# A change to a kernel

A Trainium2 kernel in Tile. Each change is traced through the code before it is run; then its result is given, and at the end why.

## The inputs

The reference program's inputs, by name, type and shape:

~~~text
x: float32 [6250, 256]
src: int32 [200000]
dst: int32 [200000]
edge_attr_128: float32 [200000, 128]
L0_gnn_W_edge: float32 [128, 256]
L0_gnn_b_edge: float32 [256]
L0_gnn_W1: float32 [256, 256]
L0_gnn_b1: float32 [256]
L0_gnn_W2: float32 [256, 256]
L0_gnn_b2: float32 [256]
L0_gnn_eps: float32 []
L0_gnn_gamma: float32 [256]
L0_gnn_beta: float32 [256]
L1_gnn_W: float32 [4, 256, 64]
L1_gnn_att: float32 [4, 128]
~~~

## The kernel

This version passes the check below. Parts that the changes do not touch are left out, as marked.

~~~python
from contextlib import ExitStack
import concourse.bass as bass
import concourse.tile as tile
from concourse import mybir
F32 = mybir.dt.float32
F32R = mybir.dt.float32r
BF16 = mybir.dt.bfloat16
I32 = mybir.dt.int32
AF = mybir.ActivationFunctionType
OP = mybir.AluOpType
AX = mybir.AxisListType
ET = mybir.EngineType
ds = bass.ds
PSUM = bass.MemoryType.PSUM
DRAM = bass.MemoryType.DRAM
P = 128
S = 14
D = 256
H = 4
F = 64
ZW = H * (F + 1)
ZR = ZW + H
WX = D + 2 * H + 1
EW = 3 * H // 2 + 1
LN_EPS = 1e-5
BN_EPS = 1e-5
SLOPE = 0.01
NEG = -1000.0
BIG = 1e30
# ... lines 30 to 36 stand in the diff
XTB = 4
FIRST = 384
CH = 512
IN_RANGE = "the value is an id of a node, which the kinds of inputs bound"
def dram_view(ap, offset, dims):
    return bass.AP(tensor=ap.tensor, offset=ap.offset + offset, ap=dims)
def group_starts(nsub):
    return list(range(0, nsub, S)) + [nsub]
def gnn(ctx, tc, io, N, E):
    nc = tc.nc
    NSUB = -(-E // P)
    gs = group_starts(NSUB)
    G = len(gs) - 1
    KT = max(1, sum(t >= NSUB - 24 for t in gs[1:-1]))
    GU = NSUB // S
    GB = min(XB_FROM, G)
    NB = -(-N // P)
    NW = (NB + 1) * P
# ... lines 55 to 59 left out
    const = ctx.enter_context(tc.tile_pool(name="const", bufs=1))
    dram = ctx.enter_context(tc.tile_pool(name="dram", bufs=1, space=DRAM))
# ... lines 62 to 66 left out
    dl_tab = dram.tile([NSUB, P], BF16, name="dl_tab")
    nc.scalar.preload_act_table_set("natural_log_exp_and_others")
    src_sb = const.tile([P, NSUB], I32, name="src_sb")
# ... lines 70 to 79 left out
    ident = consts[:, :P]
# ... lines 81 to 100 left out
    dloc = const.tile([P, NSUB], F32, name="dloc")
    pen_f = const.tile([P, NSUB + 1], F32, name="pen_f")
# ... lines 103 to 108 left out
    def minus_first(out, dst_i, firsts):
        k = firsts.shape[1]
        w = dst_i.shape[1]
# ... lines 112 to 120 left out
    def order(r, pool):
        c0, c1, _ = parts[r]
# ... lines 123 to 133 left out
    w1_sb = const.tile([P, 2, D], F32, name="w1_sb")
    w2_sb = const.tile([P, 2, D], F32, name="w2_sb")
    cols = const.tile([P, 4, 2], F32, name="cols")
    b1_c, b2_c, ga_c, bt_c = (cols[:, i, :] for i in range(4))
# ... lines 138 to 148 left out
    keep0 = const.tile([P, G], F32, name="keep0")
# ... lines 150 to 156 left out
    def load_rest():
        if G > 1:
            nc.sync.dma_start(src_sb[:, n0:], io["src_p"][:, n0:])
        nc.scalar.dma_start(w1_sb, io["W1"].rearrange("(k p) f -> p k f", p=P))
        nc.scalar.dma_start(w2_sb, io["W2"].rearrange("(k p) f -> p k f", p=P))
        nc.scalar.dma_start(cols, io["cols"].rearrange("p (a c) -> p a c", c=2))
        nc.scalar.dma_start(ope, io["eps"].partition_broadcast(P))
    def places_rest():
# ... lines 165 to 174 left out
        nc.vector.memset(keep0, 0.0)
        if G > 1:
            nc.vector.tensor_tensor(keep0[:, :G - 1], last[:, :G - 1], first[:, 1:], op=OP.is_equal)
        nc.vector.tensor_tensor(whole0, last, first, op=OP.is_equal)
        nc.vector.tensor_mul(whole0, whole0, keep0)
        nc.vector.tensor_sub(nbs, last, first)
        nc.vector.tensor_scalar(span_i, nbs[:1], float(P - 1), 0.0, op0=OP.min, op1=OP.max)
        nc.vector.memset(nbs, float(N))
        if G > 1:
            nc.vector.tensor_copy(nbs[:, :G - 1], first[:, 1:])
        nc.vector.tensor_sub(nbs, nbs, first)
        nc.vector.tensor_scalar(rnb, nbs, 1.0, None, op0=OP.max)
        nc.vector.reciprocal(rnb, rnb)
    def tables(psum, wk):
        nc.vector.memset(negs, -BIG)
        nc.vector.tensor_scalar(gout, gf_i[:1, :G], float(N - P), None, op0=OP.min)
        nc.vector.tensor_copy(oidx, fpart[:, G - KT:])
        v0 = 2 * len(parts)
        dg = wk.tile([P, G], F32, tag="hw", name="dg")
        if G > 1:
            nc.vector.tensor_sub(dg[:, :G - 1], first[:, 1:], first[:, :G - 1])
            nc.vector.tensor_scalar(dg[:, :G - 1], dg[:, :G - 1], float(P), None, op0=OP.is_gt)
            nc.vector.tensor_reduce(vio[:, v0:v0 + 1], dg[:, :G - 1], axis=AX.X, op=OP.max)
        if G > KT:
            nc.vector.tensor_scalar(vio[:, v0 + 1:v0 + 2], first[:, G - KT - 1:G - KT], float(N - P), None,
                                    op0=OP.is_gt)
        nc.vector.tensor_scalar(vio[:, v0 + 2:v0 + 3], first[:, G - 1:], float(N - P), None, op0=OP.is_lt)
        nc.vector.tensor_scalar(dg[:, :G], nbs, float(P), None, op0=OP.is_gt)
        nc.vector.tensor_reduce(vio[:, v0 + 3:v0 + 4], dg[:, :G], axis=AX.X, op=OP.max)
        vsum = wk.tile([P, 1], F32, tag="vsum", name="vsum")
        nc.vector.tensor_reduce(vsum, vio, axis=AX.X, op=OP.add)
        nc.sync.dma_start(wc[:, :, :D], io["W_h"].rearrange("(k p) f -> p k f", p=P))
        att = wk.tile([P, 2, D], F32, tag="tt", name="att", bufs=1)
# ... lines 208 to 214 stand in the diff
                nc.vector.tensor_reduce(wc[:, k, D + a * H:D + (a + 1) * H],
                                        ws.rearrange("p (h f) -> p h f", h=H), axis=AX.X, op=OP.add)
        yield
        ones_m = wk.tile([P, P], F32, tag="mk", name="ones_m")
        nc.vector.memset(ones_m, 1.0 / D)
        nc.vector.memset(wc[:, :, WX - 1:], 1.0 / D)
        pm = psum.tile([P, WX - 1], F32, tag="pt", name="pm")
        for k in range(2):
            nc.tensor.matmul(pm, ones_m, wc[:, k, :WX - 1], start=(k == 0), stop=(k == 1))
        yield
        for k in range(2):
            nc.vector.tensor_sub(wc[:, k, :WX - 1], wc[:, k, :WX - 1], pm)
        pv = psum.tile([1, 1], F32, tag="pt", name="pv")
        nc.tensor.matmul(pv, vsum, ones_m[:, :1], start=True, stop=True)
        yield
        tf = wk.tile([1, 1], F32, tag="vsum", name="tf")
        nc.vector.tensor_scalar(tf, pv, 0.0, None, op0=OP.is_gt)
        nc.vector.tensor_copy(trips, tf)
    def break_columns():
        h = NSUB // 2
        for c0, c1 in ((1, h), (h, NSUB)):
            nc.vector.tensor_tensor(pen_f[:, c0:c1], dloc[:, c0:c1], dloc[:, c0 - 1:c1 - 1], op=OP.not_equal)
            nc.vector.tensor_scalar(pen_f[:, c0:c1], pen_f[:, c0:c1], -BIG, None, op0=OP.mult)
            yield
        nc.vector.memset(pen_f[:, :GU * S].rearrange("p (g s) -> p g s", s=S)[:, :, 0], -BIG)
        for g in range(GU, G):
            nc.vector.memset(pen_f[:, gs[g]:gs[g] + 1], -BIG)
        nc.vector.memset(pen_f[:, NSUB:], -BIG)
    def break_rows(psum, wk):
        gi = wk.tile([P, 2], I32, tag="gi", name="gi", bufs=1)
        nc.vector.memset(gi, -(1 << 20))
        nc.sync.dma_start(gi[:G, :1], io["gfl"][:G].unsqueeze(1))
        if G > 1:
            nc.sync.dma_start(gi[1:G, 1:], io["gfl"][G:2 * G - 1].unsqueeze(1))
        fl = wk.tile([P, 2, G], F32, tag="fl", name="fl", bufs=1)
        whole = dloc[:, :GU * S].rearrange("p (g s) -> p g s", s=S)
        for c, e in ((0, 0), (1, S - 1)):
            nc.vector.tensor_copy(fl[:, c, :GU], whole[:, :, e])
            for g in range(GU, G):
                t = gs[g] if c == 0 else gs[g + 1] - 1
                nc.vector.tensor_copy(fl[:, c, g:g + 1], dloc[:, t:t + 1])
        pr = psum.tile([P, 2, P], F32, tag="pt", name="pr")
        for c in range(2):
            nc.tensor.transpose(pr[:G, c, :], fl[:, c, :], ident)
        yield
        gf2 = wk.tile([P, 2], F32, tag="gf2", name="gf2", bufs=1)
        nc.vector.tensor_copy(gf2, gi)
        fx = wk.tile([P, P + 1], F32, tag="fx", name="fx", bufs=1)
        lx = wk.tile([P, P + 1], F32, tag="lx", name="lx", bufs=1)
        nc.vector.memset(fx[:G, P:], BIG)
        nc.vector.tensor_copy(fx[:G, :P], pr[:G, 0])
        nc.vector.tensor_sub(lx[:G, :1], gf2[:G, 1:], gf2[:G, :1])
        nc.vector.tensor_copy(lx[:G, 1:], pr[:G, 1])
        yield
        pen = wk.tile([P, 3, P + 1], F32, tag="pen", name="pen", bufs=1)
        nc.vector.memset(pen[:G], 0.0)
        nc.vector.tensor_tensor(pen[:G, 0], fx[:G], lx[:G], op=OP.not_equal)
        nc.vector.tensor_tensor(pen[:G, 1, :P], lx[:G, 1:], lx[:G, :P], op=OP.not_equal)
        nc.vector.tensor_tensor(pen[:G, 2, :P], fx[:G, 1:], fx[:G, :P], op=OP.not_equal)
        nc.vector.tensor_scalar(pen[:G], pen[:G], -BIG, None, op0=OP.mult)
        nc.sync.dma_start(pen_tab, pen[:G].rearrange("g a p -> g (a p)"))
    def place_rows(t0, psum, wk):
        w = min(P, NSUB - t0)
        pr = psum.tile([P, P], F32, tag="pt", name="pr2")
        nc.tensor.transpose(pr[:w], dloc[:, t0:t0 + w], ident)
        yield
        yield
        pb = wk.tile([P, P], BF16, tag="pb", name="pb")
        nc.scalar.copy(pb[:w], pr[:w])
        nc.sync.dma_start(dl_tab[t0:t0 + w], pb[:w])
    def rsqrt_steps(out, var, tmp):
        nc.scalar.activation(out, var, AF.Ln, bias=eps_c)
# ... lines 287 to 295 left out
    def weave(*steps):
        todo = list(steps)
        while todo:
            todo = [s_ for s_ in todo if next(s_, True) is None]
    def rsqrt(*args):
        weave(rsqrt_steps(*args))
    def split3(out, v, pool):
        r = pool.tile(list(v.shape), F32, tag="split", name="split_r")
# ... lines 304 to 307 left out
    def rows_of(hw, psum, tag):
        p = psum.tile([P, D], F32, tag=tag, name="rows")
        for k in range(2):
            nc.tensor.transpose(p[:, k * P:(k + 1) * P], hw[:, k], ident)
        return p
    def finish(o, ag, h, rstd, pool):
        for _ in finish_steps(o, ag, h, rstd, pool):
            pass
    def finish_steps(o, ag, h, rstd, pool):
        den = ag[:, :, F]
# ... lines 318 to 322 left out
        nc.vector.tensor_tensor(t.rearrange("p (h f) -> p h f", f=F), ag[:, :, :F],
# ... lines 324 to 332 left out
        next(steps)
# ... lines 334 to 336 left out
        nc.scalar.activation(o, t, AF.Identity, bias=rs[:, 1:], scale=rs[:, :1])
    stage = ExitStack()
    tab = stage.enter_context(tc.tile_pool(name="tab", bufs=1))
    h2T = tab.tile([P, 2, NW], F32, name="h2T")
    eap = stage.enter_context(tc.tile_pool(name="eap", bufs=3))
    cuts = [0] + [min(c0, NB * P) for c0 in range(FIRST, NB * P + CH, CH)]
    if cuts[-1] - cuts[-2] > P:
# ... lines 344 to 376 stand in the diff
            nc.vector.tensor_scalar(mk, iota_r, nbs[:, g:g + 1], None, op0=OP.is_lt)
            pm = pool.tile([P, 2, P], F32, tag="pmk", name="pmk")
            for m in range(2):
                nc.vector.scalar_tensor_tensor(pm[:, m], p2[:, m], 1.0, mk, op0=OP.mult, op1=OP.mult,
                                               accum_out=g_sum[:, m, g:g + 1])
            nc.vector.tensor_scalar(g_mean[:, :, g], g_sum[:, :, g], rnb[:, g:g + 1], None, op0=OP.mult)
            for m in range(2):
                nc.vector.scalar_tensor_tensor(pm[:, m], mk, g_mean[:, m, g:g + 1], pm[:, m],
                                               op0=OP.mult, op1=OP.subtract)
                nc.scalar.activation(pm[:, m], pm[:, m], AF.Square, accum_out=g_sq[:, m, g:g + 1])
        return part
    def edge_messages(early, width, src_cols, ea, pool, gp, pe):
        xg = gp.tile([P, 2, D], F32, tag="xg", name="xg")
# ... lines 390 to 393 left out
        pt = pe.tile([P, 2, D], F32, tag="pe", name="pt")
        if early:
            nc.tensor.matmul(pt[:, :width], ones3, bias3[:, :width], start=True, stop=False)
        for i in range(width):
            nc.tensor.matmul(pt[:, i, :], ea(i), we_sb, start=not early, stop=(not early or i == width - 1))
        tt = pool.tile([P, 2, D], F32, tag="tt", name="tt")
        nc.vector.tensor_add(tt[:, :width], pt[:, :width], xg[:, :width])
        return tt
# ... lines 402 to 404 left out
    def merge(*args):
        for _ in merge_steps(*args):
            pass
    def merge_steps(m, v, s_, m_, q_, n_, total, d):
        w = m_.shape[2]
# ... lines 410 to 421 left out
    def stats_early(pool, wk):
        for k, w in (("es", SE), ("em", SE), ("eq", SE), ("dif", SE)):
# ... lines 424 to 426 left out
        if SG > 0:
# ... lines 428 to 432 left out
            yield from merge_steps(ST["em"][:, :, 0], ST["eq"][:, :, 0], g_sum[:, :, :SG], g_mean[:, :, :SG], g_sq[:, :, :SG],
                  nbs[:, :SG], rn, wk.tile([P, D], F32, tag="dif", name="dif", bufs=1)[:, :2 * SG].rearrange("p (m g) -> p m g", m=2))
            nc.vector.tensor_scalar(ST["es"][:, :, 0], ST["em"][:, :, 0], en[:, :1], None, op0=OP.mult)
        nc.vector.tensor_copy(en[:, SE - G + SG:], nbs[:, SG:])
    def stats_of_groups(mv, mp):
# ... lines 438 to 440 left out
        merge(mean, var, ST["es"], ST["em"], ST["eq"], ST["en"], 1.0 / N, ST["dif"])
        nc.vector.tensor_scalar(var, var, 1.0 / N, 0.0, op0=OP.mult, op1=OP.max)
        nc.vector.tensor_add(mean, mean, b2_c)
    AHEAD = []
    with ExitStack() as st:
        gp = st.enter_context(tc.tile_pool(name="gp", bufs=11))
        ldp = st.enter_context(tc.tile_pool(name="ldp", bufs=1))
# ... lines 448 to 501 stand in the diff
            xw = wk.tile([P, D], F32, tag="xw", name="xw", bufs=3)
            nc.sync.dma_start(xw, io["x"][ds(base, P)])
            return xw
        def first_table():
            b_bc = be_bc.unsqueeze(1).to_broadcast([P, TB, D])
            whole = N // (TB * P) * TB * P
            todo = [(r0, r0 + TB * P, P, TB) for r0 in range(0, whole, TB * P)]
            for r0 in range(whole, N, P):
                todo.append((r0, min(r0 + P, N), min(P, N - r0), 1))
            loaded = []
            for i in range(len(todo) + LEAD):
                if i < len(todo):
                    a0, a1, n, b = todo[i]
                    if wide and i % (LEAD + 1) == 0:
                        xr = pen_f[:, :TB * D].rearrange("p (b d) -> p b d", b=TB)
                    else:
                        xr = gp.tile([P, TB, D], F32, tag="xr", name="xr", bufs=LEAD + (not wide))
                    xr = xr[:n, :b]
                    nc.sync.dma_start(xr, io["x"][a0:a1].rearrange("(p b) d -> p b d", p=n))
                    loaded.append(xr)
                if i >= LEAD:
                    a0, a1, n, b = todo[i - LEAD]
                    xr = loaded.pop(0)
                    nc.vector.tensor_tensor(xr, xr, b_bc[:n, :b], op=OP.add)
                    nc.sync.dma_start(xb_tab[a0:a1].rearrange("(p b) d -> p b d", p=n), xr)
                yield
        def pieces(g):
            t0, t1 = gs[g], gs[g + 1]
            ea_t = eap.tile([P, SP_], F32, tag="ea", name="ea_t")
            cuts = [0, 2, 8, t1 - t0] if g == 0 else [0, t1 - t0]
            for c0, c1 in zip(cuts, cuts[1:]):
                if c1 > c0:
                    nc.sync.dma_start(ea_t[:, c0 * P:c1 * P], io["eaT"][:, (t0 + c0) * P:(t0 + c1) * P])
            for t in range(t0, t1):
                EA[t] = ea_t[:, (t - t0) * P:(t - t0 + 1) * P]
        def ahead():
            c0 = AHEAD[-1][1] if AHEAD else 0
            c1 = max([c for c in cuts if c0 <= c <= c0 + SP_ // 2], default=c0)
            if c1 > c0:
# ... lines 541 to 543 left out
                AHEAD.append((c0, c1, xa))
        def hot(g):
# ... lines 546 to 551 left out
            for i in range(n):
                nc.scalar.activation(oh[:, i], iota_r, AF.Square, bias=dloc[:, gs[g] + i:gs[g] + i + 1], scale=-1.0)
# ... lines 554 to 556 left out
            for c0, c1 in ((0, h), (h, n)):
                if c1 > c0:
                    nc.scalar.activation(oh[:, c0:c1], oh[:, c0:c1].bitcast(F32), AF.Relu, bias=1.0, scale=-2.0)
                yield
        def zeros():
            for c0 in range(0, NW, 640):
                nc.scalar.copy(h2T[:, :, c0:min(c0 + 640, NW)], nil.to_broadcast([P, 2, min(640, NW - c0)]))
                yield
        pairs_ = [(g, j0, min(2, gs[g + 1] - gs[g] - j0)) for g in range(G) for j0 in range(0, gs[g + 1] - gs[g], 2)]
        EA, OH, ACC, XW = {}, {}, {}, {}
        early = stats_early(stat, wk)
        PT, XG, HL = {}, {}, {}
        def fetch(k):
            g, j0, w = pairs_[k]
            XG[k] = gp.tile([P, 2, D], F32, tag="xg", name="xg")
# ... lines 572 to 576 left out
        def features(k):
            g, j0, w = pairs_[k]
            pt = PT[k] = pe.tile([P, 2, D], F32, tag="pe", name="pt")
            if g < GB:
                nc.tensor.matmul(pt[:, :w], ones3, bias3[:, :w], start=True, stop=False)
            for i in range(w):
                nc.tensor.matmul(pt[:, i, :], EA.pop(gs[g] + j0 + i), we_sb, start=not g < GB, stop=(not g < GB or i == w - 1))
        def sums(k):
            g, j0, w = pairs_[k]
            nc.vector.tensor_add(PT[k][:, :w], PT[k][:, :w], XG.pop(k)[:, :w])
# ... lines 587 to 590 left out
        def lower(k):
            g, j0, w = pairs_[k]
            nc.vector.scalar_tensor_tensor(HL[k][:, :w, 1], PT.pop(k)[:, :w], 0.0, HL[k][:, :w, 0].bitcast(F32),
                                           op0=OP.max, op1=OP.subtract)
        def add_up(k):
            g, j0, w = pairs_[k]
            n = gs[g + 1] - gs[g]
            if j0 == 0:
                ACC[g] = pg.tile([P, 2, D], F32, tag="acc", name="acc")
            hl = HL.pop(k)
            for i in range(w):
                nc.tensor.matmul(ACC[g].rearrange("p a d -> p (a d)"), OH[g][:, j0 + i],
                                 hl[:, i].rearrange("p a d -> p (a d)"), start=(j0 + i == 0), stop=(j0 + i == n - 1))
        K = len(pairs_)
        firsts_ = [k for k in range(K) if pairs_[k][1] == 0]
        lasts_ = [k for k in range(K) if k + 1 == K or pairs_[k + 1][1] == 0]
        TG = max(0, min(G - 3, GB + len(parts) + 2))
        with tc.manual_schedule(engines={ET.DVE, ET.PE, ET.Activation, ET.SP}):
            def run(gen):
                for _ in gen:
                    pass
            run(positions(0, ldp))
            pieces(0)
            bias_rows(gp.tile([P, TB * D], F32, tag="xr", name="row", bufs=LEAD + (not wide)))
            run(hot(0))
            load_rest()
            XW[0] = window(0)
            if G > 1:
                pieces(1)
# ... lines 620 to 626 stand in the diff
                features(f)
            def step(queue):
                while queue:
                    if next(queue[0], True) is None:
# ... lines 631 to 651 stand in the diff
                        pieces(g + 2)
                    else:
                        ahead()
                    if g + 1 < G:
                        XW[g + 1] = window(g + 1)
                    if g == GB - 1:
                        while step(rest):
                            pass
                j = k - firsts_[g] if k < K else 99
                if k + LOOK < K:
                    fetch(k + LOOK)
                if k < K:
                    sums(k)
                    upper(k)
                    if 1 <= k:
# ... lines 667 to 679 stand in the diff
                    run(fill)
                elif 2 <= k < 31 and k % 3:
                    next(fill, None)
                if j >= 1 and k >= 3:
# ... lines 684 to 695 stand in the diff
                    step(rest)
                if g >= GB:
                    step(checks)
                if k < K and g == TG and pairs_[k][1] == 0:
                    while step(side):
# ... lines 701 to 717 stand in the diff
    if "h2T" in io:
        nc.sync.dma_start(io["h2T"].rearrange("(k p) n -> p k n", p=P), h2T)
    def middle(h2T, stats, ahead=()):
        with ExitStack() as st:
            mp = st.enter_context(tc.tile_pool(name="mp", bufs=1))
            BB = CH // P
            yp = st.enter_context(tc.tile_pool(name="yp", bufs=2))
            zp = st.enter_context(tc.tile_pool(name="zp", bufs=1))
            sm = st.enter_context(tc.tile_pool(name="sm", bufs=3))
            pz = st.enter_context(tc.tile_pool(name="pz", bufs=4, space=PSUM))
# ... lines 728 to 739 left out
            late = [ci for ci, (c0, c1) in enumerate(cs) if not any(a0 <= c0 and c1 <= a1 for a0, a1, _ in ahead)]
# ... lines 741 to 745 left out
            for ci, (c0, c1) in enumerate(cs):
# ... lines 747 to 749 left out
            def relus(ci, k):
# ... lines 751 to 753 left out
                nc.scalar.activation(M["hn", ci][:, k, :c1 - c0], h2T[:, k, c0:c1], AF.Relu,
                                     bias=sh[:, k:k + 1], scale=sc[:, k:k + 1])
            def add_x(ci):
                c0, c1 = cs[ci]
                hn = M["hn", ci][:, :, :c1 - c0]
                nc.vector.tensor_tensor(hn, hn, M.pop(("xt", ci)), op=OP.add)
# ... lines 760 to 773 left out
            def products(ci):
                c0, c1 = cs[ci]
                hn, sq = M.pop(("hn", ci)), M.pop(("sq", ci))
                qs = M["out", ci] = []
                for b in range((c1 - c0) // P):
                    if b % 2 == 0:
                        qs.append(pz.tile([P, 2, 4 * P], F32, tag="pz", name="q"))
# ... lines 781 to 786 left out
            def tables_out(ci):
                c0, c1 = cs[ci]
                nb = (c1 - c0) // P
                qs = M.pop(("out", ci))
                two = [(q, j, min(2, nb - j)) for j, q in zip(range(0, nb, 2), qs)]
                mm = sm.tile([P, BB, 2], F32, tag="mm", name="mm")
                for q, j, n in two:
# ... lines 794 to 801 left out
                next(steps)
# ... lines 803 to 805 left out
                for q, j, n in two:
# ... lines 807 to 829 left out
            with tc.manual_schedule(engines={ET.DVE, ET.PE, ET.Activation, ET.SP}):
# ... lines 831 to 843 left out
                for i in range(nch + 3):
                    d = iter(tables_out(i - 3)) if 0 <= i - 3 < nch else iter(())
                    at(relus, i, 0)
                    next(d, None)
# ... lines 848 to 854 left out
                    next(d, None)
# ... lines 856 to 858 left out
                    if i in late and todo:
                        load(todo.pop(0))
# ... lines 861 to 864 left out
    rest_.enter_context(tc.manual_schedule(engines={ET.DVE, ET.PE, ET.Activation, ET.SP}))
    middle(h2T, stats_of_groups, AHEAD)
    stage.close()
    with ExitStack() as st:
        one = st.enter_context(tc.tile_pool(name="one2", bufs=1))
        ring = one.tile([P, RING * S, ZR], F32, name="ring")
        ohp = st.enter_context(tc.tile_pool(name="ohp2", bufs=2))
        wk = st.enter_context(tc.tile_pool(name="wk2", bufs=3))
        yp = st.enter_context(tc.tile_pool(name="yp2", bufs=YB))
        ps = st.enter_context(tc.tile_pool(name="ps2", bufs=1, space=PSUM))
        pa = st.enter_context(tc.tile_pool(name="pa2", bufs=2, space=PSUM))
# ... lines 876 to 881 left out
        for i in range(3):
# ... lines 883 to 886 left out
            downs.append(d_)
            ups.append(u_)
        T = {"slot": 0}
# ... lines 890 to 895 left out
        def gather(g):
# ... lines 897 to 900 left out
            for j, t in enumerate(groups(g)):
# ... lines 902 to 905 left out
        def loads(g):
            n = size(g)
            base = nc.values_load(gf_i[:1, g:g + 1], engines=[ET.SP], min_val=0, max_val=N - 1,
                                  skip_runtime_bounds_check_because=IN_RANGE)
# ... lines 910 to 919 left out
        def load_h(g):
            base = nc.values_load(gf_i[:1, g:g + 1], engines=[ET.SP], min_val=0, max_val=N - 1,
                                  skip_runtime_bounds_check_because=IN_RANGE)
            hw = wk.tile([P, 2, P], F32, tag="hw", name="hw2")
# ... lines 924 to 983 left out
        def rows_between(g):
# ... lines 985 to 989 left out
            both = wk.tile([H, 2, P], F32, tag="both", name="both")
# ... lines 991 to 1018 left out
        def weigh(g, j0, w):
            n = size(g)
            if j0 == 0:
                T["acc", g] = pa.tile([P, H, F + 1], F32, tag="acc", name="acc2")
# ... lines 1023 to 1027 left out
                nc.tensor.matmul(T["acc", g].rearrange("p h f -> p (h f)"), T["oh", g][:, j0 + i, :],
                                 y[:, i].rearrange("p h f -> p (h f)"), start=(j0 + i == 0), stop=(j0 + i == n - 1))
        def leave(g):
            acc = T["acc", g]
            px = rows_of(T.pop(("hw", g)), ps, "px")
            if g > 0:
                pcs = wk.tile([1, ZW], F32, tag="pcs", name="pcs")
                nc.scalar.copy(pcs, T.pop(("pc", g - 1)))
            yield
            if g + 1 < G:
                ag = wk.tile([P, H, F + 1], F32, tag="ag2", name="ag2", bufs=2)
                nc.scalar.copy(ag, acc)
            yield
            if g > 0:
                cr = wk.tile([1, H, F + 1], F32, tag="cr", name="cr")
                if g > 1:
                    nc.vector.scalar_tensor_tensor(pcs, T.pop(("cr", g - 1)).rearrange("p h f -> p (h f)"),
                                                   whole0[:1, g - 1:g], pcs, op0=OP.mult, op1=OP.add)
                nc.vector.tensor_tensor(cr, pcs.rearrange("p (h f) -> p h f", f=F + 1),
                                        T.pop(("dm", g)).unsqueeze(2).to_broadcast([1, H, F + 1]), op=OP.mult)
                nc.vector.tensor_add(acc[:1], acc[:1], cr)
                T["cr", g] = cr
            o = wk.tile([P, D], F32, tag="o", name="o")
            steps = finish_steps(o, T.pop(("acc", g)), px, T.pop(("edw", g))[:, EW - 1:], wk)
            next(steps)
            yield
            if g + 1 < G:
                pc = T["pc", g] = ps.tile([1, ZW], F32, tag="pc", name="pc")
                nc.tensor.matmul(pc, ohlast[:, g:g + 1], ag.rearrange("p h f -> p (h f)"), start=True, stop=True)
            next(steps)
            yield
            for _ in steps:
                pass
            if g + KT < G:
                obase = nc.values_load(gout[:1, g:g + 1], engines=[ET.SP], min_val=0, max_val=N - P,
                                       skip_runtime_bounds_check_because="the value is a minimum with the bound")
                nc.sync.dma_start(io["out"][ds(obase, P)], o)
# ... lines 1065 to 1072 left out
        def among(gg):
            return [g for g in gg if 0 <= g < G]
        def summed(i):
            return among([i - 2] if i <= turn else [i - 2, i - 1] if i == turn + 1 else [i - 1])
        def run(gen):
            for _ in gen:
                pass
        def step(queue):
            while queue:
                if next(queue[0], True) is None:
                    return
                queue.pop(0)
        with tc.manual_schedule(engines={ET.DVE, ET.PE, ET.Activation, ET.SP}):
# ... lines 1086 to 1095 left out
            for i in range(G + 2):
                work = summed(i)
                units = [(g, *u) for g in work for u in pairs(g)]
                hots = [onehots(g) for g in summed(i + 1)]
                outs = [leave(g) for g in summed(i - 1) if ("acc", g) in T]
                parts_, spots = iter(()), []
# ... lines 1102 to 1111 left out
                if i + 2 < G:
                    parts_ = dst_parts(i + 2)
                def some(k, parts=True):
                    for _ in range(min(k, len(units))):
                        weigh(*units.pop(0))
                        if parts:
                            next(parts_, None)
                if i == G - 1 and i > turn + 1:
# ... lines 1120 to 1122 left out
                    step(hots)
                    some(2)
                    step(hots)
# ... lines 1126 to 1128 left out
                    step(hots)
                    step(outs)
                    while units or hots:
                        some(1)
                        step(hots)
# ... lines 1134 to 1136 left out
                while out:
# ... lines 1138 to 1149 left out
                step(hots)
                some(1)
                step(outs)
                step(hots)
                some(1)
                step(hots)
# ... lines 1156 to 1159 left out
                step(hots)
                step(outs)
                some(1)
                step(hots)
                some(1)
                while outs:
                    step(outs)
                while units or hots:
                    some(1)
                    step(hots)
                    if len(work) > 1 and not out and len(units) < 4 and ("acc", work[0]) in T:
                        out = [leave(work[0])]
                    step(out)
                for _ in parts_:
                    pass
    rest_.close()
    def blocks(body):
        with ExitStack() as st:
            one = st.enter_context(tc.tile_pool(name="slow", bufs=1))
# ... lines 1179 to 1182 left out
            with tc.For_i(0, NB, 1):
# ... lines 1184 to 1186 left out
                base = nc.values_load(lo_i[:1], engines=[ET.SP, ET.Activation], min_val=0, max_val=N - P,
                                      skip_runtime_bounds_check_because="the value is a minimum with the bound")
                body(lo_f, base)
    def edge_columns(t, lo_f, pool):
        sc_ = pool.tile([P, 1], I32, tag="s_src", name="s_src")
        dc_ = pool.tile([P, 1], I32, tag="s_dst", name="s_dst")
        nc.sync.dma_start(sc_, io["src_p"][:, ds(t, 1)])
        nc.sync.dma_start(dc_, io["dst_p"][:, ds(t, 1)])
# ... lines 1195 to 1200 left out
    def slow_first(h2T, lo_f, base):
        with ExitStack() as st:
            pool = st.enter_context(tc.tile_pool(name="sl0", bufs=1))
            pps = st.enter_context(tc.tile_pool(name="sl0p", bufs=1, space=PSUM))
            tot = pool.tile([P, D], F32, name="tot")
            nc.vector.memset(tot, 0.0)
            with tc.For_i(0, NSUB, 1) as t:
                sc_, oh = edge_columns(t, lo_f, pool)
                ea1 = pool.tile([P, P], F32, name="ea1")
                nc.sync.dma_start(ea1, io["eaT"][:, ds(t * P, P)])
                tt = edge_messages(False, 1, lambda i: sc_, lambda i: ea1, pool, pool, pps)
                nc.vector.tensor_scalar(tt[:, 0], tt[:, 0], 0.0, None, op0=OP.max)
                acc = pps.tile([P, D], F32, name="s_acc")
                nc.tensor.matmul(acc, oh, tt[:, 0], start=True, stop=True)
                nc.vector.tensor_add(tot, tot, acc)
            xw = pool.tile([P, 2, P], F32, name="xw")
            nc.sync.dma_start(xw, io["xT"].rearrange("(k p) n -> p k n", p=P)[:, :, ds(base, P)])
            pT = pps.tile([P, 2, P], F32, tag="pt", name="s_pT")
            for k in range(2):
# ... lines 1220 to 1227 stand in the diff
            pps = st.enter_context(tc.tile_pool(name="sl1p", bufs=1, space=PSUM))
            fp = pool.tile([P, 1], F32, name="s_fp")
            nc.vector.tensor_add(fp, iota_c, lo_f)
            e7w = pool.tile([P, EW], F32, name="s_edw")
            nc.sync.dma_start(e7w, ed_tab[ds(base, P)])
            edw = e7w.bitcast(BF16)[:, :3 * H]
            hw = pool.tile([P, 2, P], F32, name="s_hw2")
            nc.sync.dma_start(hw, hT_tab.rearrange("(k p) n -> p k n", p=P)[:, :, ds(base, P)])
            sel = pool.tile([H, H, P], F32, name="s_sel")
            nc.vector.tensor_copy(sel, ident[:H, :H].unsqueeze(2).to_broadcast([H, H, P]))
# ... lines 1238 to 1242 left out
            def logits(t):
# ... lines 1244 to 1248 left out
                nc.sync.dma_start(dbc, io["dst_row"][ds(t * P, P)].partition_broadcast(P))
                ohT = pool.tile([P, P], BF16, tag="s_ohT", name="s_ohT")
                nc.vector.tensor_scalar(ohT, dbc, fp, None, op0=OP.is_equal)
                pd = pps.tile([P, H, 3], F32, tag="s_pd", name="s_pd")
# ... lines 1253 to 1261 left out
            with tc.For_i(0, NSUB, 1) as t:
                zg, oh, ohT, v = logits(t)
                pv = pps.tile([H, P], F32, tag="s_pv", name="s_pv")
                nc.tensor.transpose(pv, v, ident)
                vT = pool.tile([H, P], F32, name="s_vT")
                nc.scalar.copy(vT, pv)
                pen = pool.tile([P, P], F32, name="s_pen")
                nc.vector.tensor_scalar(pen, ohT, -1.0, BIG, op0=OP.add, op1=OP.mult)
                pb = pps.tile([P, H, P], F32, name="s_pb")
# ... lines 1271 to 1278 left out
            with tc.For_i(0, NSUB, 1) as t:
                zg, oh, ohT, v = logits(t)
                pd = pps.tile([P, H, 3], F32, tag="s_pd", name="s_pdm")
# ... lines 1282 to 1291 left out
                acc = pps.tile([P, ZW], F32, name="s_acc1")
                nc.tensor.matmul(acc, oh, y.rearrange("p h f -> p (h f)"), start=True, stop=True)
                nc.vector.tensor_add(tot, tot, acc.rearrange("p (h f) -> p h f", f=F + 1))
            o = pool.tile([P, D], F32, name="s_o")
            finish(o, tot, rows_of(hw, pps, "s_px"), e7w[:, EW - 1:], pool)
            nc.sync.dma_start(io["out"][ds(base, P)], o)
    def stats_of_all(h2T):
        def stats(mv, mp):
            cuts = [(c, min(c + 512, N)) for c in range(0, N, 512)]
            st6 = mp.tile([P, 2, len(cuts), 6], F32, name="st6")
            for k in range(2):
                for i, (c0, c1) in enumerate(cuts):
                    nc.vector.bn_stats(st6[:, k, i, :], h2T[:, k, c0:c1])
                nc.vector.bn_aggr(mv[:, k, :], st6[:, k].rearrange("p a b -> p (a b)"))
        return stats
    redo = nc.values_load(trips, min_val=0, max_val=1, skip_runtime_bounds_check_because="it is 0 or 1")
    with tc.For_i(0, redo, 1):
        with tc.tile_pool(name="tab_s", bufs=1) as ts_:
            h2s = ts_.tile([P, 2, NW], F32, name="h2s")
            nc.vector.memset(h2s, 0.0)
            blocks(lambda lo_f, base: slow_first(h2s, lo_f, base))
            if "h2T" in io:
                nc.sync.dma_start(io["h2T"].rearrange("(k p) n -> p k n", p=P), h2s)
            middle(h2s, stats_of_all(h2s))
        blocks(slow_second)
def kernel(**inputs):
# ... lines 1318 to 1322 left out
    N, E = x.shape[0], src.shape[0]
    NSUB = -(-E // P)
    starts = group_starts(NSUB)
    EP = NSUB * P
    NW = (-(-N // P) + 1) * P
    def padded(v, n, fill):
        return np.concatenate([v, np.full((n - v.shape[0],), fill, v.dtype)])
    def by_part(v):
        return np.concatenate([v[a * P:b * P].reshape(P, b - a) for a, b in zip(starts, starts[1:])], axis=1)
    def columns(v):
        return v.reshape(2, P).T
    xT = np.zeros((D, NW), x.dtype)
    xT[:, :N] = x.T
    xp = np.zeros((NW, D), x.dtype)
    xp[:N] = x
    eap = np.zeros((EP, P), ea.dtype)
    eap[:E] = ea
    eaT = np.concatenate([eap[a * P:b * P].reshape(P, b - a, P).transpose(2, 1, 0).reshape(P, (b - a) * P)
                          for a, b in zip(starts, starts[1:])], axis=1)
# ... lines 1342 to 1345 left out
    firsts = np.concatenate([np.zeros((1,), dst.dtype), dst[[t * P for t in starts[1:-1]]]])
    lasts = dst[[min(t * P, E) - 1 for t in starts[1:]]]
    arrays = {
# ... lines 1349 to 1360 left out
        "att": a["L1_gnn_att"].reshape(H, 2, F).transpose(1, 0, 2).reshape(2 * H * F),
# ... lines 1362 to 1364 left out
    io = {k[3:]: nc.dram_tensor(k, v.shape, mybir.dt.from_np(v.dtype), kind="ExternalInput").ap()
# ... lines 1366 to 1373 left out
kernel.debug = {}
~~~

## The check

Each version is built for the chip and then run in the instruction-level simulator with its race detector on. The run must end, and the outputs must be finite and agree with the reference within bounds. A version can fail by a data race, a semaphore race, a deadlock, NaN or inf, wrong values, a read of memory that it has not written, or a refusal by the build. The simulator fills memory that was never written with NaN and refuses most reads of bytes that still belong to an earlier tile. Tile gives a tile its slot at its first write; tiles of one tag take their slots in the order in which the code first writes them, while other ready work may be reordered; a deadlock over slots is found when the kernel is built.

## Change 1, to the kernel above

~~~diff
--- before.py
+++ after.py
@@ -30,7 +30,7 @@
 XB_FROM = 8
 TB = 4
 LEAD = 2
-LOOK = 3
+LOOK = 4
 RING = 5
 YB = 8
 SHORT = 7
@@ -208,7 +208,7 @@
         nc.sync.dma_start(att, io["att"].partition_broadcast(P).rearrange("p (a f) -> p a f", a=2))
         yield
         yield
-        ws = wk.tile([P, D], F32, tag="ag", name="ws")
+        ws = wk.tile([P, D], F32, tag="dif", name="ws", bufs=1)
         for k in range(2):
             for a in range(2):
                 nc.vector.tensor_mul(ws, wc[:, k, :D], att[:, a, :])
@@ -344,33 +344,25 @@
         cuts.insert(-1, cuts[-1] - P)
     cs = list(zip(cuts, cuts[1:]))
     stat = stage.enter_context(tc.tile_pool(name="stat", bufs=1))
-    def mlp(hw, h2_dst, pool, pps, parts_=(None,), room=None):
-        w = len(parts_) * P
-        p1 = pps.tile([P, 2, w], F32, tag="pt", name="p1")
-        r1 = pool.tile([P, 2, w], F32, tag="r1", name="r1", bufs=1)
-        for m in range(2):
-            for k in range(2):
-                nc.tensor.matmul(p1[:, m, :], w1_sb[:, k, m * P:(m + 1) * P], hw[:, k, :w],
-                                 start=(k == 0), stop=(k == 1))
-            yield 1 if m == 0 else 3
+    def product(p, w_, hw, m):
+        for k in range(2):
+            nc.tensor.matmul(p[:, m, :], w_[:, k, m * P:(m + 1) * P], hw[:, k], start=(k == 0), stop=(k == 1))
+    def relu1(r1, p1):
         for m in range(2):
             nc.scalar.activation(r1[:, m, :], p1[:, m, :], AF.Relu, bias=b1_c[:, m:m + 1])
-        if room and not room[1] and len(parts_) > 1:
-            room[0] = 3
-        yield 3
-        p2 = pps.tile([P, 2, w], F32, tag="pt", name="p2")
+    def add_b2(h2, p2):
         for m in range(2):
-            for k in range(2):
-                nc.tensor.matmul(p2[:, m, :], w2_sb[:, k, m * P:(m + 1) * P], r1[:, k, :],
-                                 start=(k == 0), stop=(k == 1))
-            yield 1 if m == 0 else 3
-        for i, part in enumerate(parts_):
-            for m in range(2):
-                nc.scalar.activation(h2_dst(m, i), p2[:, m, i * P:(i + 1) * P], AF.Identity, bias=b2_c[:, m:m + 1])
-        for i, part in enumerate(parts_):
-            if part is not None:
-                yield 1
-                part(p2[:, :, i * P:(i + 1) * P])
+            nc.scalar.activation(h2(m), p2[:, m], AF.Identity, bias=b2_c[:, m:m + 1])
+    def mlp(hw, h2, pool, pps):
+        p1 = pps.tile([P, 2, P], F32, tag="pt", name="p1")
+        r1 = pool.tile([P, 2, P], F32, tag="r1", name="r1", bufs=1)
+        for m in range(2):
+            product(p1, w1_sb, hw, m)
+        relu1(r1, p1)
+        p2 = pps.tile([P, 2, P], F32, tag="pt", name="p2")
+        for m in range(2):
+            product(p2, w2_sb, r1, m)
+        add_b2(h2, p2)
     def part_stats(g, pool):
         def part(p2):
             mk = pool.tile([P, P], F32, tag="mk", name="mk")
@@ -448,54 +440,76 @@
         wk = st.enter_context(tc.tile_pool(name="wk", bufs=2))
         hlp = st.enter_context(tc.tile_pool(name="hlp", bufs=6))
         ohp = st.enter_context(tc.tile_pool(name="ohp", bufs=3))
-        pe = st.enter_context(tc.tile_pool(name="pe", bufs=4, space=PSUM))
-        pg = st.enter_context(tc.tile_pool(name="pg", bufs=3, space=PSUM))
+        pe = st.enter_context(tc.tile_pool(name="pe", bufs=5, space=PSUM))
+        pg = st.enter_context(tc.tile_pool(name="pg", bufs=2, space=PSUM))
         pps = st.enter_context(tc.tile_pool(name="pps", bufs=1, space=PSUM))
         carried = [None]
         wide = pen_f.shape[1] >= TB * D
-        def totals(g, acc, xw, hw):
-            ag = wk.tile([P, D], F32, tag="ag", name="ag")
+        AG = {}
+        taken = [False]
+        def totals(g, acc, xw):
+            ag = AG[g] = wk.tile([P, D], F32, tag="ag", name="ag")
             nc.vector.scalar_tensor_tensor(ag, xw, opem[:, g:g + 1], acc[:, 1], op0=OP.mult, op1=OP.add)
             nc.vector.tensor_add(ag, ag, acc[:, 0])
-            yield 3
-            pT = acc[:, 0].rearrange("p (k n) -> p k n", k=2)
-            for k in range(2):
-                nc.tensor.transpose(pT[:, k, :], ag[:, k * P:(k + 1) * P], ident)
-            yield 4
-            nc.scalar.copy(hw, pT)
-            yield 1
+        def carry(g, hw):
             old = carried[0]
-            if old is not None:
-                nc.vector.tensor_add(hw[:, :, 0], hw[:, :, 0], old)
             if g + 1 < G:
                 end = nc.values_load(span_i[:1, g:g + 1], engines=[ET.DVE], min_val=0, max_val=P - 1,
                                      skip_runtime_bounds_check_because="the value is clamped")
-                new = wk.tile([P, 2], F32, tag="carry", name="carry")
-                nc.vector.tensor_scalar(new, pT[:, :, ds(end, 1)].rearrange("p k o -> p (k o)"), keep0[:, g:g + 1],
+                new = carried[0] = wk.tile([P, 2], F32, tag="carry", name="carry")
+                nc.vector.tensor_scalar(new, hw[:, :, ds(end, 1)].rearrange("p k o -> p (k o)"), keep0[:, g:g + 1],
                                         None, op0=OP.mult)
                 if old is not None:
                     nc.vector.scalar_tensor_tensor(new, old, whole0[:, g:g + 1], new, op0=OP.mult, op1=OP.add)
-                carried[0] = new
-        HW = {}
-        room = [0, False]
-        def flush(g, acc, xw):
-            two = G - G % 2 - 2
-            if g < two and g % 2 == 0:
-                HW[g + 1] = wk.tile([P, 2, 2 * P], F32, tag="hw", name="hw")
-                yield from totals(g, acc, xw, HW[g + 1][:, :, :P])
-                return
-            hw = HW.pop(g, None)
-            if hw is None:
-                hw = wk.tile([P, 2, P], F32, tag="hw", name="hw1")
-                yield from totals(g, acc, xw, hw)
-                both = [g]
-            else:
-                yield from totals(g, acc, xw, hw[:, :, P:])
-                both = [g - 1, g]
-            yield -3
+            if old is not None:
+                nc.vector.tensor_add(hw[:, :, 0], hw[:, :, 0], old)
+        def flush(gg):
+            n = len(gg)
+            taken[0] = True
+            pT = pps.tile([P, n, 2, P], F32, tag="pt", name="pT")
+            for i, g in enumerate(gg):
+                ag = AG.pop(g)
+                for k in range(2):
+                    nc.tensor.transpose(pT[:, i, k, :], ag[:, k * P:(k + 1) * P], ident)
+            yield 3, False
+            hw = wk.tile([P, 2, n * P], F32, tag="hw", name="hw")
+            nc.scalar.copy(hw.rearrange("p k (i c) -> p i k c", i=n), pT)
+            taken[0] = False
+            yield 1, False
+            for i, g in enumerate(gg):
+                carry(g, hw[:, :, i * P:(i + 1) * P])
+            yield 6, True
+            taken[0] = True
+            p1 = pps.tile([P, 2, n * P], F32, tag="pt", name="p1")
+            product(p1, w1_sb, hw, 0)
+            yield 1, False
+            product(p1, w1_sb, hw, 1)
+            yield 2, False
+            r1 = wk.tile([P, 2, n * P], F32, tag="r1", name="r1", bufs=1)
+            relu1(r1, p1)
+            taken[0] = False
             bases = [nc.values_load(gf_i[:1, q:q + 1], engines=[ET.Activation], min_val=0, max_val=N - 1,
-                                    skip_runtime_bounds_check_because=IN_RANGE) for q in both]
-            yield from mlp(hw, lambda m, i: h2T[:, m, ds(bases[i], P)], wk, pps, [part_stats(q, wk) for q in both], room)
+                                    skip_runtime_bounds_check_because=IN_RANGE) for q in gg]
+            yield 5, True
+            taken[0] = True
+            p2 = pps.tile([P, 2, n * P], F32, tag="pt", name="p2")
+            product(p2, w2_sb, r1, 0)
+            yield 1, False
+            product(p2, w2_sb, r1, 1)
+            yield 3, False
+            of = [p2[:, :, i * P:(i + 1) * P] for i in range(n)]
+            for b, p_ in zip(bases, of):
+                add_b2(lambda m: h2T[:, m, ds(b, P)], p_)
+            yield 1, False
+            for g, p_ in zip(gg, of):
+                part_stats(g, wk)(p_)
+            taken[0] = False
+        class Spare:
+            def tile(self, shape, dtype, tag, name):
+                t = pe.tile([P, 2, D], F32, tag="pe", name=name).rearrange("p a d -> p (a d)")
+                if len(shape) == 2:
+                    return t[:shape[0], :shape[1]]
+                return t[:shape[0], :shape[1] * shape[2]].rearrange("p (a b) -> p a b", a=shape[1])
         def window(g):
             base = nc.values_load(gf_i[:1, g:g + 1], engines=[ET.SP], min_val=0,
                                   max_val=N - 1, skip_runtime_bounds_check_because=IN_RANGE)
@@ -620,7 +634,7 @@
             side = [positions(r, ldp) for r in range(1, len(parts))]
             rest = [first_table()]
             checks = [order(r, ldp) for r in range(len(parts))]
-            hots, active, extras = iter(()), [], []
+            hots, active, extras, due, pair, made = iter(()), [], [], [], [], LOOK - 1
             fill = zeros()
             for f in range(min(LOOK, K)):
                 fetch(f)
@@ -631,21 +645,25 @@
                         return True
                     queue.pop(0)
                 return False
-            def drive(k, hurry):
+            def drive(k, g):
+                def gap(n):
+                    return k + (1 if g >= G - 3 else (n + 1) // 2 if g >= G - 6 else n)
+                while due and k >= due[0][0]:
+                    _, q, acc, xw = due.pop(0)
+                    totals(q, acc, xw)
+                    pair.append(q)
+                    if q % 2 or q == G - 1:
+                        active.append([gap(3), flush(list(pair)), True])
+                        pair.clear()
                 for a in list(active):
-                    if k >= a[0] and (a[2] > 0 or active[0] is a):
-                        a[2] = next(a[1], 0)
-                        if hurry and a[2] > 0 and k < K:
-                            a[2] = next(a[1], 0)
-                        if a[2] == 0:
+                    if k >= a[0] and not (a[2] and taken[0]):
+                        n = next(a[1], None)
+                        if n is None:
                             active.remove(a)
                         else:
-                            a[0] = k + (1 if hurry else abs(a[2]))
-                            if a[2] < 0:
-                                a[2] = -1
+                            a[0], a[2] = gap(n[0]), n[1]
             for k in range(K + 2):
                 g = pairs_[min(k, K - 1)][0]
-                hurry = room[1] = g >= G - 3
                 if k < K and pairs_[k][1] == 0:
                     hots = hot(g + 1) if g + 1 < G else iter(())
                     if g + 2 < G:
@@ -667,13 +685,14 @@
                         lower(k - 1)
                 elif k == K:
                     lower(k - 1)
-                if k + LOOK < K:
-                    features(k + LOOK)
+                while made < min(k + LOOK - bool(extras), K - 1):
+                    made += 1
+                    features(made)
                 if k >= 2:
                     add_up(k - 2)
                     if k - 2 in lasts_:
                         gg = pairs_[k - 2][0]
-                        active.append([k + (1 if hurry else 4), flush(gg, ACC.pop(gg), XW.pop(gg)), 1])
+                        due.append((k + (1 if g >= G - 3 else 4), gg, ACC.pop(gg), XW.pop(gg)))
                 if k == min(2, K - 1):
                     places_rest()
                 if k == (31 if G > 8 else 1):
@@ -684,12 +703,9 @@
                     next(hots, None)
                 if k < K and pairs_[min(k + 1, K - 1)][0] != g:
                     run(hots)
-                drive(k, hurry)
-                if room[0]:
-                    room[0] -= 1
-                    if extras and next(extras[0], True) is not None:
-                        extras.pop(0)
-                        room[0] = 0
+                drive(k, g)
+                if extras and next(extras[0], True) is not None:
+                    extras.pop(0)
                 if len(side) >= len(parts) - 1 or not rest:
                     step(side)
                 if 2 <= k < K and k % 2 == 0:
@@ -701,17 +717,16 @@
                         pass
                     while step(checks):
                         pass
-                    extras = [tables(pps, wk), break_columns(), break_rows(pps, wk)]
-                    extras += [place_rows(t0, pps, wk) for t0 in range(0, NSUB, P)]
-                    room[0] = 0
+                    extras = [tables(Spare(), wk), break_columns(), break_rows(Spare(), wk)]
+                    extras += [place_rows(t0, Spare(), wk) for t0 in range(0, NSUB, P)]
                 if k == K - 1:
                     ahead()
                 if k >= K - 19:
                     next(early, None)
             run(early)
-            while active:
+            while due or active:
                 k += 1
-                drive(k, True)
+                drive(k, G)
             for q in (side, rest, checks, extras):
                 while step(q):
                     pass
@@ -1220,8 +1235,7 @@
                 nc.tensor.transpose(pT[:, k, :], tot[:, k * P:(k + 1) * P], ident)
             hw = pool.tile([P, 2, P], F32, name="s_hw")
             nc.vector.scalar_tensor_tensor(hw, xw, ope, pT, op0=OP.mult, op1=OP.add)
-            for _ in mlp(hw, lambda m, i: h2T[:, m, ds(base, P)], pool, pps):
-                pass
+            mlp(hw, lambda m: h2T[:, m, ds(base, P)], pool, pps)
     def slow_second(lo_f, base):
         with ExitStack() as st:
             pool = st.enter_context(tc.tile_pool(name="sl1", bufs=1))
~~~

### Trace

1. Diff, in order.
- `LOOK` goes 3 to 4: prologue depth and tags "xg" and "pe".
- `ws` moves from tag "ag" to tag "dif", `bufs=1`.
- `mlp` splits into `product`, `relu1`, `add_b2`.
- PSUM pools: `pe` 4 to 5, `pg` 3 to 2, `pps` stays 1.
- `totals`, `carry`, `flush` and `taken` replace the old generators. Transposes go to a `pps` tile `pT`, no longer into `acc`.
- `Spare` takes setup PSUM tiles from tag "pe".
- `drive`, `due`, `pair` and `made` pace the work.
- `extras` step every trip. The slow path calls `mlp` directly.

2. PSUM space. A `pe` tile is 2*256*4 = 2048 bytes, one bank; `acc` is the same. `pT` with n=2 is 2*2*128*4 = 2048, and `p1` and `p2` are 2*256*4 = 2048. The sum 5+2+1 = 8 banks fits exactly. SBUF: "hw" still holds at most [P,2,256], "r1" likewise, and "dif" already existed at [P,D]. Nothing grows.

3. Does the feature lookahead overrun five "pe" slots? At trip k, `lower(k - 1)` pops `PT[k-1]` before `while made < min(k + LOOK - bool(extras), K - 1)`. At k=1, made goes from 4 to 5 and the live set is 1..5, five tiles. The first trip has made=3, goes to 4, live 0..4. At the end made stops at K-1. The new tile waits only for `lower(k-1)`, earlier on DVE. Closed.

4. Is there room for a `Spare` tile? `extras` is filled after that trip's features, with five live. On the next trip `lower` frees one, and the limit k+3 adds none, so four stay live and one slot is free. In `tables`, `pm` is read by the subtraction before `pv` is first written. `break_rows` reads `pr` entirely in its second step. `place_rows` holds one `pr2` over two yields. Generators run one after another, and the limit rises only on the trip after the last one ends. Shapes: [P,264], [1,1], [P,2,128], [P,128] all fit 512 columns, and `Spare.tile` handles two and three dimensions. Closed.

5. `pg` with two slots. `add_up` finishes group g two trips after its last pair, and `due` adds 4 more. The first `add_up` of g+2 comes seven trips after that of g+1, so `totals(g)` is issued before it. For late groups the delay is 1. Only the last group can be short, and it needs the slot of G-3, long read. Closed.

6. The single `pps` bank under manual order. Steady flush from trip 0: `pT` 0, copy 3, carry 4, `p1` 10 and 11, relu 13, `p2` 18 and 19, bias 22, stats 23. The next starts at 14: `pT` 14, copy 17, carry 18, `p1` 24. Each claim of the bank follows release by its last reader, guarded by `not (a[2] and taken[0])`; the middle steps yield False and touch only their own tile. Closed.

7. Can a later flush write `r1` (one buffer) before the earlier one's `p2` products? Near the end, with G odd and at least 11, and s=start(G-5), flush B has relu at s+18, and flush C may take `pT` in the same trip. C copies at s+19, B claims `p2` at s+20 (B stands first in `active`), and C's `p1` must wait until B's stats at s+23. A `pT` holder needs at least two more trips before `p1`, so B gets in first. For these two flushes the order holds with the shortened gaps.

8. Tag "ag", two slots. A pair is transposed about three trips after its second total; the next total comes seven trips after. Worst case: G odd and a last group of one pair. `totals(G-1)` is then issued in the same `drive` as the transposes of G-3 and G-2, but ahead of them. DVE waits for PE there; do those transposes need any later DVE work? Their inputs are written, `pT` was read earlier, and PE's earlier `add_up` needs only earlier DVE work. No cycle.

9. Carry. `new` is taken from `hw[:, :, ds(end, 1)]` before `old` is added to column 0, as the old code took it from the PSUM copy without `old`. For a whole group `whole0` adds `old`. Groups run in order within a flush, and flushes do not overtake one another. Two live "carry" tiles suffice. The values agree.

10. `h2T`. `add_b2` calls its lambda at once, so `b` is current. Windows are written in group order, so overlaps are overwritten as before. Zeros must be issued before the first window: for G > 8 they end at trip 31, and at G=9 the first bias step is near trip 36; for steady gaps it is 44. At G ≤ 8 they end at trip 1. Closed.

11. `hw` permutation: `"p k (i c) -> p i k c"` gives [P,n,2,128], equal to `pT`; `product` reads `hw[:, k]` of n*128 columns. ScalarE reads PSUM and writes SBUF, which is legal. In one bank the m=0 group closes before m=1 starts, so the clearing of bits that the Trainium skill's PSUM page describes harms no open sum.

12. Tag "dif". Could `ws` fall between the first write and last read of `dif` in `stats_early`? `ws` is written at start(TG)+3. `early` begins at K-19. With large G, TG = GB+len(parts)+2 and `ws` is far earlier. With TG = G-3 and a full last group, `ws` falls at K-18, one step after `early` began; there a live `dif` would block DVE on itself. `SG` and the yields of `merge_steps` are left out, so this does not close for mid-sized G. The `wide` branch, NSUB of at least 1023, shows that large inputs are among those meant.

13. Do early statistics read `g_sum` before it is written? G even: the pair (G-8, G-7) finished near start(G-3)+4 in the old pacing and finishes near start(G-3)+2 now. G odd gives (G-7, G-6) three or four trips later, past the start of `early` in both versions. The definition of `SG` is left out, and nothing printed shows a failure. Tag "mk": two tiles per stats step beside `ones_m`; the first is fully read before the second needs a slot.

14. Forecast. The bank and slot counts close exactly, and the ordering flags hold at steady state and at the tail. The riskiest new access is the shared `pps` bank, closed by `if k >= a[0] and not (a[2] and taken[0])`. The remaining doubt is a slot deadlock on "dif" at mid-sized G. A pass is the likelier result.

Verdict before the run: it passes the check (chance of passing: 77 in 100).

### Result

The version deadlocked.

~~~text
DeadlockException: Deadlock detected!
Tile xg_19548 (needed by I-19551, InstDMACopy from kernel.py::588) is waiting for a slot of tag 'xg' (without tag= or offset=, a tile's tag is its name) of pool 'gp' (bufs=11); all of that tag's slots are held by xg_19240, xg_19266, xg_19287, xg_19315, xg_19366, xg_19388, xg_19422, xg_19445, xg_19472, xg_19500, xg_19523.
Tile ag_19335 (needed by I-19336, InstTensorScalarPtr from kernel.py::452) is waiting for a slot of tag 'ag' (without tag= or offset=, a tile's tag is its name) of pool 'wk' (bufs=2); all of that tag's slots are held by ag_19056, ag_19234.
Tile pT_19358 (needed by I-19359, InstMatmult from kernel.py::473) is waiting for a slot of tag 'pt' of pool 'pps' (bufs=1); all of that tag's slots are held by p2_19237.
Tile xw_19470 (needed by I-19471, InstDMACopy from kernel.py::517) is waiting for a slot of tag 'xw' (without tag= or offset=, a tile's tag is its name) of pool 'wk' (bufs=3); all of that tag's slots are held by xw_18915, xw_19085, xw_19264.
If the tiles on a line above must be live at the same time, raise bufs= for their tag or give some of them another tag.
  line 1384, in kernel: with tile.TileContext(nc) as tc, ExitStack() as ctx:
~~~

## Trying a fix

`ag_19335` (`totals`) finds both slots held by `ag_19056` and `ag_19234`, whose transposes write `pT_19358`; that tile waits for `p2_19237`. Step 8 saw `totals` issued ahead of those transposes but missed an older flush's `p2`. The case is G even, seven trips per group. `totals(G-5)` comes at start(G-4)+5, where `p2` is claimed; its statistics fall four trips later, at start(G-3)+2. There the shortened delay puts `totals(G-4)`. `drive` emits totals, statistics, `pT`: DVE waits for the transposes, PE for `p2`, and `p2` for statistics behind the total. The change's `due` loop, placed before the `active` loop, set this off. The repair issues the statistics and transposes first. Moving the loop keeps the slot counts and pacing. The "xg" and "xw" waits follow from the stalled DVE.

~~~diff
--- before.py
+++ after.py
@@ -649,4 +649,11 @@
                 def gap(n):
                     return k + (1 if g >= G - 3 else (n + 1) // 2 if g >= G - 6 else n)
+                for a in list(active):
+                    if k >= a[0] and not (a[2] and taken[0]):
+                        n = next(a[1], None)
+                        if n is None:
+                            active.remove(a)
+                        else:
+                            a[0], a[2] = gap(n[0]), n[1]
                 while due and k >= due[0][0]:
                     _, q, acc, xw = due.pop(0)
@@ -656,11 +663,4 @@
                         active.append([gap(3), flush(list(pair)), True])
                         pair.clear()
-                for a in list(active):
-                    if k >= a[0] and not (a[2] and taken[0]):
-                        n = next(a[1], None)
-                        if n is None:
-                            active.remove(a)
-                        else:
-                            a[0], a[2] = gap(n[0]), n[1]
             for k in range(K + 2):
                 g = pairs_[min(k, K - 1)][0]
~~~

Statistics now release `p2`, PE transposes the old pair, and only then does DVE reach the third `ag`. A new flush still starts no sooner than the next trip, since `gap` adds at least one, so the bank order is unchanged. Recounting odd G and a one-pair last group finds no third total in an earlier trip than the transposes. No space is added. The "dif" overlap of step 12 remains the main risk, behind partly unseen lines. Chance of passing: 83 in 100.

The patched version passed the check.

The pass confirms that issuing the due totals after the active flushes ends the deadlock; it does not prove the derived trip numbers, and the patched version was not run on a chip. The patch cures the fault for the check with two "ag" slots. It gives up the total's place ahead of the statistics on DVE in a shared drive. A third "ag" slot, if SBUF has room, would be another place to mend.

## Why change 1 failed

The deciding rule is a slot wait inside a fixed engine order: under `tc.manual_schedule` DVE cannot pass an instruction that waits for a slot, so whatever frees that slot must not depend on a later DVE instruction. The rule comes from the code and the message. Before the change the transposes went into `acc` itself, so freeing an "ag" tile did not wait for the one-slot `pps` bank.

On a chip. The build stops while the instructions are being ordered, so no program exists and nothing reaches a chip.

The trace in hindsight. Step 8 went wrong. It found the right shape, a third total issued in the drive that transposes the held pair, but tried only "G odd and a last group of one pair". It then closed with "`pT` was read earlier, and PE's earlier `add_up` needs only earlier DVE work", which leaves out the DVE reads of `part_stats`, issued later in that same drive. Its "the next total comes seven trips after" also fails near the end, where `due` shortens its delay from 4 to 1.

Step 6 ran only steady gaps. Step 7's order for `r1` holds for the two flushes it follows, but its trips are for odd G only. Working `gap` and `taken` on from group G-6 would have shown the drive.

Step 14 repeats the miss: it takes the guard on `taken` as enough for the shared bank at the tail. That guard orders the claims of the bank, but not `totals` against the read that frees it. The slot count was not the fault, since the patched version passes with two "ag" slots.

Step 12's doubt about "dif" was not this fault. The message does not name that tag, and the patched version keeps `ws` there.

To carry over. When a flush is delayed by a shared one-slot bank while its input tiles stay held, run the shortened tail gaps for both parities. In each drive, check whether a new input tile is written on the engine ahead of the read that frees the bank.
